# A change to a kernel

A Trainium2 kernel in raw Bass. Each change is traced through the code before it is run; then its result is given, and at the end why.

## The inputs

From the reference program:

~~~python
kernel_name = 'mk_adaln_ffn_d4_seqx_r8_746b77'
~~~

The reference program's inputs, by name, type and shape:

~~~text
x: float32 [64, 32, 512]
itok_B_8_3872: int32 [64]
itok_B_1_14: int32 [64]
itok_B_0_7: int32 [64]
itok_B_9_3973: int32 [64]
L0_cond_log_dt: float32 [32]
L0_cond_C: float32 [32, 64, 2]
L0_cond_log_A_real: float32 [32, 64]
L0_cond_A_imag: float32 [32, 64]
L0_cond_D: float32 [32]
L0_ffn_weight_fp8: float8_e4m3fn [512, 512]
L0_ffn_weight_scale: float32 [1]
L1_cond_weight: float32 [16, 512, 512]
L1_ffn_w1: float32 [1376, 512]
L1_ffn_w2: float32 [1376, 512]
L1_ffn_w3: float32 [512, 1376]
L2_cond_W: float32 [512, 512]
L2_cond_Wr: float32 [8, 512]
L2_cond_A: float32 [8, 16, 512]
L2_cond_B: float32 [8, 512, 16]
L2_ffn_Wq: float32 [64, 512]
L2_ffn_Wr: float32 [48, 64]
L2_ffn_aux_keys: float32 [128, 64]
L2_ffn_aux_values: float32 [128, 512]
L2_ffn_Wvd: float32 [32, 512]
L2_ffn_Wvu: float32 [512, 32]
L2_ffn_Wu1: float32 [128, 512]
L2_ffn_bu1: float32 [128]
L2_ffn_Wu2: float32 [1, 128]
L2_ffn_bu2: float32 [1]
L2_ffn_gate_w1: float32 []
L2_ffn_gate_bias: float32 []
L2_ffn_log_rel: float32 [128]
L3_cond_conv_w: float32 [1, 1, 5]
L3_ffn_W: float32 [512, 512]
L3_ffn_b: float32 [512]
L3_ffn_A: float32 [512, 32]
L3_ffn_Bmat: float32 [32, 512]
L3_ffn_LiMEs: float32 [8, 32]
~~~

## The kernel

This version passes the check below. Parts that the changes do not touch are left out, as marked.

~~~python
import numpy as np
import concourse.bass as bass
from concourse import mybir
from contextlib import ExitStack
f32 = mybir.dt.float32
f16 = mybir.dt.float16
bf16 = mybir.dt.bfloat16
i32 = mybir.dt.int32
u8 = mybir.dt.uint8
u16 = mybir.dt.uint16
ALU = mybir.AluOpType
ACT = mybir.ActivationFunctionType
AX = mybir.AxisListType
P = 128
NB, S, D = 64, 32, 512
TOK = NB * S
DC = D // P
TB = 4
TW = TOK // TB
NT = TW // P
TT = TOK // P
MODES = 64
LA, LC = 16, 32
# ... lines 24 to 27 left out
ADAPT = 16
GB = 4
GX = 3
GA = 3
NGR = (NB + ADAPT * (GB - 1)) // GB
HID = 1376
HCH = [min(P, HID - P * c) for c in range((HID + P - 1) // P)]
NH = len(HCH)
E, R = 8, 16
BOT, RDIM, NSLOT, VB = 64, 48, 128, 32
RANK = 32
# ... lines 39 to 41 left out
CMULT = LC + LA
# ... lines 43 to 47 left out
BOUNDS = ((NF4[:-1] + NF4[1:]) * np.float32(0.5)).astype(np.float32)
STEPS = (NF4[1:] - NF4[:-1]).astype(np.float32)
STEEP = 2.0 ** 40
ROUND = float(1.5 * 2 ** 23)
LOG2E = float(np.log2(np.e))
LN2_HI = float(np.float32(0.693359375))
LN2_LO = float(np.log(2.0) - 0.693359375)
TWO_PI = 2 * np.pi
PI_A = float(np.float32(6.28125))
PI_B = float(np.float32(np.round((TWO_PI - 6.28125) * 2 ** 21) / 2 ** 21))
PI_C = float(np.float32(TWO_PI - 6.28125 - PI_B))
C_ID = 0
C_MUL = C_ID + P
C_IOTA = C_MUL + CMULT
# ... lines 62 to 68 stand in the diff
    c[:, C_MUL:C_MUL + CMULT] = np.concatenate([np.arange(LC), LC * np.arange(LA)])
    c[:, C_IOTA:C_IOTA + P] = np.arange(P)
# ... lines 71 to 77 stand in the diff
    ctx = ExitStack()
    with ctx:
        def sb(name, shape, dt=f32):
            return ctx.enter_context(nc.sbuf_tensor(name, shape, dt))
        ps = ctx.enter_context(nc.psum_tensor("ps", [P, 8, 512], f32))
        kpad = nc.dram_tensor("kpad", [S, KROW], f32, kind="Internal")
        xkeep = nc.dram_tensor("xkeep", [P, DC, TOK], f32, kind="Internal")
        X = sb("X", [P, DC, TOK])
        Yp = sb("Yp", [P, DC * TOK + GB * S])
# ... lines 87 to 102 left out
        both = [wf[:, wl0 + o * 2 * HL:wl0 + (o + 1) * 2 * HL] for wf, o in ((w1f, 0), (w1f, 1), (w1f, 2), (w2f, 0))]
        rest = w2f[:, wl0 + 2 * HL:wl0 + 2 * HL + DC * 2 * HR].rearrange("p (k m h) -> p k m h", k=DC, m=2)
        cst = sb("cst", [P, C_COLS])
        ident = cst[:, C_ID:C_ID + P]
        ones = sb("ones", [P, P])
# ... lines 108 to 113 left out
        NTR = LC + 2 * LA
        trig = w1f[:, 0:S * NTR].rearrange("p (h m) -> p h m", h=S)
        dec = w1f[:, S * NTR:S * (NTR + CMULT)].rearrange("p (h m) -> p h m", h=S)
        whole = w2f[:, 0:S * NTR].rearrange("p (h m) -> p h m", h=S)
        n0 = S * NTR
        pc = w2f[:, n0:n0 + S * LA].rearrange("p (h m) -> p h m", h=S)
        pq = w2f[:, n0 + S * LA:n0 + 2 * S * LA].rearrange("p (h m) -> p h m", h=S)
        n0 += 2 * S * LA
        HQ = S // 4
# ... lines 123 to 125 left out
        sm = w2f[:, n0:n0 + 32 * S].rearrange("p (k h) -> p k h", h=S)
# ... lines 127 to 145 left out
        oneh = sb("oneh", [NB, NB + ADAPT + 1])
# ... lines 147 to 165 left out
        avT = yf[:, 0:512].rearrange("p (c o) -> p c o", c=DC)
        wvd = yf[:, 512:640].rearrange("p (c o) -> p c o", c=DC)
        aT = yf[0:RANK, 640:1152]
# ... lines 169 to 190 left out
        sg = [yf[:, (DC * TOK // TW - 2 + i) * TW:(DC * TOK // TW - 1 + i) * TW] for i in range(2)]
        in_y = [yf[:, i * TW:(i + 1) * TW] for i in range(DC * TOK // TW - 2)]
        in_x = [X[:, i // TB, i % TB * TW:(i % TB + 1) * TW] for i in range(DC * TB)]
        in_t = [tf[:, i * TW:(i + 1) * TW] for i in range(4)]
        UPS = ([(tb, c) for c in range(NH - 3) for tb in range(TB - 1)] +
# ... lines 196 to 201 stand in the diff
        for i, n in enumerate(UPS):
            if i >= T_FIRST:
                slots[n] = in_t.pop(0)
            elif n[0] == 0:
                slots[n] = in_y.pop(0)
            elif n[0] == 1 or n[0] == 2 and n[1] < DC * TB - NH:
                slots[n] = in_x.pop(0)
                kept_x.append(n)
            elif n[0] == 2 and n[1] < NH - 3:
# ... lines 211 to 214 left out
        NP, KH, OH = TB // 2, (NH - 1) // 2, DC // 2
        PRODUCTS = [(kind, o) for kind in "1263754" for o in range(OH)]
        NPROD = len(PRODUCTS)
# ... lines 218 to 243 left out
        X_FIRST = min(UPS.index(n) for n in kept_x)
# ... lines 245 to 291 left out
        lv = sb("lv", [P, TT])
        lvs = sb("lvs", [P, 2])
        lrn = sb("lrn", [P, TT])
# ... lines 295 to 301 stand in the diff
                p_prep a_v1 p_v2 p_lg d_gl a_ge d_gate p_ha a_ha p_gx d_hg p_c2 a_c2 g_xc
                p_tr d_st p_q a_q p_gup a_gu p_lr a_lr p_sc d_am a_pr a_lv p_lv a_sg d_un a_gt
                d_pn p_pt a_pt p_aux d_x3 p_za a_zt d_yd d_ys a_yg d_gex p_gb a_g d_zg p_sl d_mx g_mx d_lg3 a_e3 d_th a_mk
# ... lines 305 to 307 left out
        UNITS = [(1, c) for c in range(NH)] + [(3, q) for q in range(4)]
        NU = len(UNITS)
        LEV = len(BOUNDS)
# ... lines 311 to 317 left out
        QB = np.cumsum([0] + [2 if k == 1 else (NH + 3) // 4 for k, _ in UNITS]).tolist()
# ... lines 319 to 327 left out
        def normed(eng, u):
            if u == 0:
                eng.wait_ge(s["g_nrm"], 1)
            else:
                eng.wait_ge(s["d_nrm"], u)
# ... lines 333 to 353 left out
        def quant_dests(u):
            kind, c = UNITS[u]
# ... lines 356 to 370 left out
            for m, c0 in enumerate(range(0, NH, 4)):
                k = min(4, NH - c0)
                whole = sum(HCH[c0 + i] == P for i in range(k))
                src = ps[:, QBANK[n + m], :].rearrange("p (c r) -> p c r", c=4)
                pairs = [(W3T[:, c0:c0 + whole, rows], src[:, 0:whole, :])]
                if whole < k:
                    r = HCH[c0 + k - 1]
# ... lines 378 to 383 stand in the diff
            return 2 * OH * p + OH * ["M1", "C10"].index(name) + o + 1
        def tok(tb):
            return slice(tb * TW, (tb + 1) * TW)
        def tile(tb, t):
            return slice(tb * TW + t * P, tb * TW + (t + 1) * P)
# ... lines 389 to 394 stand in the diff
            sp.dma_start(cst[:, :], A["const"]).then_inc(s["l_cst"], 16)
            for i, r in enumerate(halves):
                sp.dma_start(sm[r, 3 + i, :], A["C_re"]).then_inc(s["l_s5"], 16)
                sp.dma_start(sm[r, 4 - i, :], A["C_im"]).then_inc(s["l_s5"], 16)
            sp.dma_start(leni[:, 0, :], A["len0"].partition_broadcast(P)).then_inc(s["l_len"], 16)
# ... lines 400 to 405 stand in the diff
                             ).then_inc(s["l_dsk"], 16)
            for c in range(DC):
                sp.dma_start(uc[:, c, :], A["xconv"][c]).then_inc(s["l_u"], 16)
            def load_unit(u):
                kind, c = UNITS[u]
                if u >= 2:
                    sp.wait_ge(s["m_ready"], 15 * (u - 1))
# ... lines 413 to 415 left out
                if kind == 1:
# ... lines 417 to 419 left out
                else:
                    g, q = c // 2, c % 2
                    o = q * (2 * HID - HALF)
                    for k in range(2):
                        cols = slice(k * HALF // 2, (k + 1) * HALF // 2)
# ... lines 425 to 433 stand in the diff
            kv = kpad.ap()
            sp.wait_ge(s["d_zp0"], 1)
            sp.dma_start(kv[:, 0:PAD], zpad).then_inc(s["l_kpz"], 16)
            kr = kv[:, PAD:KROW].rearrange("h (a c) -> a h c", a=LA)
            sp.wait_ge(s["d_k"], 1)
            for q in range(4):
                sp.dma_start(kr[:, q * HQ:(q + 1) * HQ, :], ksb[q * 32:q * 32 + LA, :, :]).then_inc(s[f"l_kp{q}"], 16)
            sp.wait_ge(s["l_kpz"], 16)
            for g in range(HG):
# ... lines 443 to 445 left out
                if g * GH % HQ == 0:
                    sp.wait_ge(s[f"l_kp{g * GH // HQ}"], 16)
# ... lines 448 to 456 left out
            def keep(tb):
                sp.wait_ge(s["d_x1"], (tb + 1) * DC)
                sp.dma_start(xkeep.ap()[:, :, tok(tb)], X[:, :, tok(tb)]).then_inc(s["l_keep"], 16)
            def load_adapter(a):
                w = a % NWS
                if w == 2:
                    sp.dma_start(w3f[:, 2 * DC * D:2 * DC * D + (DC - 1) * D].rearrange("p (c o) -> p c o", c=DC - 1),
                                 A["wa"][a][0:(DC - 1) * P, :].rearrange("(c p) o -> p c o", p=P)).then_inc(s["l_wa2"], 16)
                    sp.dma_start(wb, A["wa"][a][(DC - 1) * P:, :]).then_inc(s["l_wa2"], 16)
# ... lines 466 to 496 left out
            sp.wait_ge(s["m_ready"], 15 * NU)
            for dst, name in ((l2a, "l2a"), (l2u, "wu1"), (l2q, "wq")):
                sp.dma_start(dst, A[name].rearrange("(c p) o -> p c o", p=P)).then_inc(s["l_late"], 16)
            sp.dma_start(l2b, A["l2b"]).then_inc(s["l_late"], 16)
            sp.wait_ge(s["p_qt"], QB[NU])
            sp.wait_ge(s["p_gu"], TB * NH)
            sp.dma_start(l2w, A["l2w"].rearrange("(c p) o -> p c o", p=P)).then_inc(s["l_late"], 16)
            sp.dma_start(wvu, A["wvu"]).then_inc(s["l_late"], 16)
            sp.wait_ge(s["p_down"], done_step(1, "1", OH - 1))
            sp.wait_ge(s["d_mix"], MIX["T1", 1])
            sp.wait_ge(s["l_keep"], 16 * TB)
            for tb in range(TB):
                sp.dma_start(X[:, :, tok(tb)], xkeep.ap()[:, :, tok(tb)]).then_inc(s["l_back"], 16)
            sp.wait_ge(s["p_down"], done_step(1, "5", OH - 1))
            sp.dma_start(wz[:, :, ZA:YM], A["l3a"].rearrange("(c p) o -> p c o", p=P)).then_inc(s["l_l3"], 16)
# ... lines 512 to 514 left out
            sp.wait_ge(s["p_down"], NP * NPROD)
            sp.dma_start(l3w, A["l3w"].rearrange("(c p) o -> p c o", p=P)).then_inc(s["l_l3w"], 16)
            sp.wait_ge(s["a_zt"], TB)
            sp.wait_ge(s["d_ys"], 1)
            for oc in range(DC):
                sp.dma_start(zq[oc * RANK:(oc + 1) * RANK, :], zt[ZA:YM, :]).then_inc(s["l_zq"], 16)
# ... lines 521 to 525 left out
        @block.gpsimd
        def _(pool):
            nc.gpsimd.memset(sm[:, 5, :], 0.0).then_inc(s["g_dsk"], 1)
# ... lines 529 to 550 stand in the diff
                             (kk[BOT:BOT + 1, 0:NSLOT], A["log_rel"].partition_broadcast(1)),
                             (bu1[:, :], A["bu1"].rearrange("(n a) -> n a", a=1)), (wu2[:, :], A["wu2"]),
                             (gsc[:, 0:1], A["gate_w1"].partition_broadcast(P)),
# ... lines 554 to 559 left out
                pool.dma_start(dst, src).then_inc(s["l_sml"], 16)
            for q in range(2):
                pool.dma_start(lim[q * 32:q * 32 + E, :], A["lim"]).then_inc(s["l_sml"], 16)
# ... lines 563 to 569 stand in the diff
            nc.gpsimd.tensor_copy(kdk[:, :, 0], sm[:, 5, 0:HQ]).then_inc(s["g_dsk"], 1)
            h, w = unit_shape(0)
            pool.wait_ge(s["d_rmx"], 1)
            r = raw[0:h, 0, 0:w].rearrange("p (n k) -> p n k", k=BLK)
            nc.gpsimd.tensor_tensor(r, r, rmax[0:h, 0:w // BLK].unsqueeze(2).to_broadcast([h, w // BLK, BLK]),
                                    ALU.mult).then_inc(s["g_nrm"], 1)
            pool.wait_ge(s["d_ord"], 1)
            g0 = GX + GA
            first = [pool.value_load(order[0:1, g0 + i:g0 + i + 1], min_val=0, max_val=NB - 1) for i in range(14)]
            pool.wait_ge(s["d_x1"], TB * DC)
            pool.sem_inc(s["g_xs"], g0 - GB + 1)
            for i, b in enumerate(first):
                pool.tensor_copy(Y[:, :, (g0 + i) * S:(g0 + i + 1) * S], X[:, :, bass.ds(b * S, S)]).then_inc(s["g_xs"], 1)
            with pool.Fori((g0 + 14) // 4, NB // 4) as t:
                bs = [pool.value_load(order[0:1, bass.ds(t * 4 + i, 1)], min_val=0, max_val=NB - 1) for i in range(4)]
# ... lines 585 to 590 stand in the diff
                with pool.Fori(0, TW // S // 4) as t:
                    bs = [pool.value_load(order[0:1, bass.ds(t * 4 + (tb * (TW // S) + i), 1)], min_val=0, max_val=NB - 1)
                          for i in range(4)]
                    for i, b in enumerate(bs):
                        pool.tensor_tensor(X[:, :, bass.ds(b * S, S)], X[:, :, bass.ds(b * S, S)],
                                           fo[tb][:, :, bass.ds(t * (4 * S) + i * S, S)], ALU.add
                                           ).then_inc(s["g_x2"], 1)
            pool.wait_ge(s["p_down"], done_step(1, "5", OH - 1))
            nc.gpsimd.memset(wz[:, :, 2 * E:ZA], 0.0).then_inc(s["g_pad"], 1)
            pool.wait_ge(s["a_w16"], 1)
            nc.gpsimd.tensor_copy(wz[:, :, E:2 * E], w16[:, :, :]).then_inc(s["g_pad"], 1)
# ... lines 602 to 605 left out
                                        ).then_inc(s["g_xc"], 1)
            pool.wait_ge(s["d_mx"], 1)
            nc.gpsimd.partition_all_reduce(gm2, mx2, P, bass.bass_isa.ReduceOp.absmax).then_inc(s["g_mx"], 1)
# ... lines 609 to 624 stand in the diff
            nc.scalar.activation(v1, ps[0:VB, 7, 192:192 + NSLOT], ACT.Copy).then_inc(s["a_v1"], 1)
            nc.scalar.activation(w16[:, :, :], ps[:, 7, 320:320 + DC * E].rearrange("p (c e) -> p c e", c=DC),
                                 ACT.Copy).then_inc(s["a_w16"], 1)
            act.wait_ge(s["p_rke"], 1)
            nc.scalar.activation(kk[0:BOT, 0:NSLOT], ps[0:BOT, 7, 352:352 + NSLOT], ACT.Copy).then_inc(s["a_kk"], 1)
            def level(m):
# ... lines 631 to 633 left out
                if m >= 2:
                    act.wait_ge(s["m_used"], m - 1)
                nc.scalar.activation(above[0:h, m % 2, 0:w], raw[0:h, u % 2, 0:w], ACT.Relu,
                                     scale=STEEP, bias=cst[0:h, C_BND + i:C_BND + i + 1]).then_inc(s["m_ready"], 1)
            def evac_quant(u):
                for m, pairs in enumerate(quant_dests(u)):
                    act.wait_ge(s["p_qt"], QB[u] + m + 1)
# ... lines 641 to 656 left out
            for i, b in enumerate(first):
                act.activation(Y[:, :, (GX + i) * S:(GX + i + 1) * S], X[:, :, bass.ds(b * S, S)], ACT.Copy
                               ).then_inc(s["a_xs"], 1)
            evac_quant(1)
            for a in range(ADAPT):
                for k in parts_of(K_AD, a, K_FFN0[-1]):
                    level(k)
                lo, hi = bounds[a:a + 2]
                with act.If(lo < hi), act.Fori(lo, hi) as g:
# ... lines 666 to 668 left out
                    act.activation(Up[:, :, bass.ds(t * S, GB * S)],
                                   gslot[:, bass.ds(g % NG, 1), :, :].rearrange("p a c n -> p (a c) n"),
                                   ACT.Copy).then_inc(s["ad_out"], 1)
                for u in turns_ad(a):
                    evac_quant(u)
            def layer1_out(p):
                for o in range(OH):
                    act.wait_ge(s["p_down"], done_step(p, "1", o))
                    if p:
                        act.wait_ge(s["d_mix"], MIX["U3", p - 1, o])
                    nc.scalar.activation(u1[o], ps[:, BANK1["1"] + o, :], ACT.Copy).then_inc(s["a_out1"], 1)
                for o in range(OH):
                    act.wait_ge(s["p_c10"], OH * p + o + 1)
                    if p:
                        act.wait_ge(s["d_mix"], MIX["T4", p])
                    nc.scalar.activation(fo[2 * p + 1][:, OH + o, :], ps[:, BANK1["c"] + o, :], ACT.Copy).then_inc(s["a_out1"], 1)
            for n, (tb, c) in enumerate(UPS):
                h = HCH[c]
                for k in parts_of(K_UP, n, AD_LAST):
# ... lines 688 to 703 stand in the diff
            act.wait_ge(s["p_v2"], 1)
            nc.scalar.activation(v2, ps[:, 7, :], ACT.Copy).then_inc(s["a_v2"], 1)
            nc.scalar.activation(v2T, ps[:, 5, :].rearrange("p (c k) -> p c k", c=DC), ACT.Copy).then_inc(s["a_v2"], 1)
            act.wait_ge(s["d_x2"], NB)
            act.wait_ge(s["g_x2"], NB // 2)
            def logits(tb):
                act.wait_ge(s["p_lgt"], tb + 1)
                if tb:
                    act.wait_ge(s["p_lg"], tb)
                nc.scalar.activation(lgT, ps[:, 1, 0:P], ACT.Copy).then_inc(s["a_lgt"], 1)
            def rank_in(tb):
# ... lines 715 to 717 left out
                nc.scalar.activation(ha, ps[:, 0, :], ACT.Copy).then_inc(s["a_ha"], 1)
                act.wait_ge(s["d_gl"], tb + 1)
                nc.scalar.activation(ge, ge, ACT.Exp).then_inc(s["a_ge"], 1)
            logits(0)
            rank_in(0)
            act.wait_ge(s["p_va"], 1)
            nc.scalar.activation(va, ps[:, 3, 0:P], ACT.Copy).then_inc(s["a_va"], 1)
            for tb in range(TB):
# ... lines 726 to 728 left out
                nc.scalar.activation(Y[:, :, tok(tb)], ps[:, 4:8, :], ACT.Copy).then_inc(s["a_c2"], 1)
# ... lines 730 to 735 left out
                nc.scalar.activation(qT[0:BOT, TW // 2:], ps[BOT:, 1, 0:TW // 2], ACT.Copy).then_inc(s["a_q"], 1)
# ... lines 737 to 739 left out
                nc.scalar.activation(lrn[:, tb * NT:(tb + 1) * NT], ps[:, 5, 0:NT], ACT.Copy).then_inc(s["a_lr"], 1)
# ... lines 741 to 753 left out
            def turned(tb):
                act.wait_ge(s["p_pt"], tb + 1)
                nc.scalar.activation(PT[:, tok(tb)], ps[:, 4 + tb % 2, :], ACT.Copy).then_inc(s["a_pt"], 1)
            def slices(tb):
                act.wait_ge(s["p_za"], tb + 1)
                nc.scalar.activation(zt[:, tok(tb)], ps[0:YM, tb, :], ACT.Copy).then_inc(s["a_zt"], 1)
# ... lines 760 to 767 left out
            for tb in range(TB):
                act.wait_ge(s["p_gb"], tb + 1)
                nc.scalar.activation(G[:, tok(tb)], ps[:, tb % 2, :], ACT.Copy).then_inc(s["a_g"], 1)
            act.wait_ge(s["d_lg3"], 1)
            nc.scalar.activation(pr3, lg3, ACT.Exp).then_inc(s["a_e3"], 1)
            act.wait_ge(s["d_th"], 1)
            nc.scalar.activation(mk3, mk3, ACT.Sigmoid, scale=2.0).then_inc(s["a_mk"], 1)
            act.wait_ge(s["p_wt"], 1)
            nc.scalar.activation(wT, ps[0:64, 0, :], ACT.Copy).then_inc(s["a_wt"], 1)
        @block.tensor
# ... lines 778 to 796 stand in the diff
            nc.tensor.transpose(ps[0:RDIM, 7, 128:128 + BOT], rq48[:, :], ident[0:BOT, 0:BOT])
            for c in range(DC):
                mm(ps[0:VB, 7, 192:192 + NSLOT], wvd[:, c, :], avT[:, c, :], c == 0, c == DC - 1)
            for c in range(DC):
                last = mm(ps[:, 7, 320 + c * E:320 + (c + 1) * E], aT[:, c * P:(c + 1) * P], limT[:, :], True, True)
            last.then_inc(s["p_prep"], 1)
            pe.wait_ge(s["a_rk"], 2)
# ... lines 804 to 809 stand in the diff
                n = QB[u]
                acc = acc_of(u)
                groups = []
                if kind == 1:
# ... lines 814 to 822 left out
                for m, group in enumerate(groups):
                    if free_bank(n + m):
                        pe.wait_ge(s["a_qt"], free_bank(n + m))
                    elif n + m < 2:
                        pe.wait_ge(s["d_k"], 1)
                        pe.wait_ge(s["a_kk"], 1)
# ... lines 829 to 832 left out
                    last.then_inc(s["p_qt"], 1)
            pe.wait_ge(s["l_u"], 16 * DC)
# ... lines 835 to 867 left out
            for a in range(ADAPT):
                lo, hi = bounds[a:a + 2]
                pe.wait_ge(s[f"l_wa{a % NWS}"], WSINC[a % NWS] * (a // NWS + 1))
                with pe.If(lo < hi), pe.Fori(lo, hi) as g:
                    t = pe.value_load(order[0:1, bass.ds(g + (NB + ADAPT + 1), 1)], min_val=0, max_val=NB - 1)
                    pe.wait_ge(s["d_xs"], GX)
                    pe.wait_ge(s["a_xs"], GA)
                    pe.wait_ge(s["ad_out"], g + 1)
                    pe.wait_ge(s["g_xs"], t + 1)
                    for oc in range(DC):
                        for c in range(DC):
                            last = mm(gslot[:, bass.ds(g % NG, 1), oc, :].rearrange("p a n -> p (a n)"),
                                      WS[a % NWS][c][:, oc * P:(oc + 1) * P],
                                      Yp[:, bass.ds(t * S + c * TOK, GB * S)], c == 0, c == DC - 1)
# ... lines 882 to 884 left out
            pe.wait_ge(s["ad_out"], hi + NG)
            def up(n):
                tb, c = UPS[n]
                h = HCH[c]
# ... lines 889 to 895 stand in the diff
                            for m in (1, 0):
                                for j in range(2):
                                    o = (2 * (1 - m) + j) * HR
                                    mm(ps[o:o + HR, 2 + n % 2, :], rest[:, k, m, :], Up[:, k, tok(tb + j)], k == 0, k == DC - 1)
                    for k in range(DC):
                        last = mm(ps[:, n % 2, :], both[k], Up[:, k, tok(tb)], k == 0, k == DC - 1)
                    last.then_inc(s["p_gu"], 1)
                    return
                for wf, bk in ((w1f, n % 2), (w2f, 2 + n % 2)):
                    for k in range(DC):
                        last = mm(ps[0:h, bk, :], chunk(wf, c)[:, k, :], Up[:, k, tok(tb)], k == 0, k == DC - 1)
                last.then_inc(s["p_gu"], 1)
            def step(p, kind, o):
                lo, hi = 2 * p, 2 * p + 1
                oc, oh = slice(o * P, (o + 1) * P), slice((OH + o) * P, (OH + o + 1) * P)
                rest = None
# ... lines 912 to 918 stand in the diff
                        pe.wait_ge(s["a_out1"], out_done("C10", p - 1, o))
                    terms = [(A12[:, k, oc], H[lo, KH + k]) for k in range(KH)]
                    rest = (oc, lo)
                elif kind == "6":
                    if p:
                        pe.wait_ge(s["d_mix"], MIX["C21", p - 1, o])
                    pe.wait_ge(s["d_mix"], MIX["T2", p])
# ... lines 926 to 932 stand in the diff
                    pe.wait_ge(s["d_mix"], MIX["C11", p, o])
                    mm(ps[:, BANK1["c"] + o, :], W3T[0:HCH[-1], NH - 1, oh], H[hi, NH - 1][0:HCH[-1], :], True, True
                       ).then_inc(s["p_c10"], 1)
                    pe.wait_ge(s["a_out1"], out_done("M1", p, o))
                    pe.wait_ge(s["d_mix"], MIX["T3", p])
                    terms = [(A21[:, k, oc], H[hi, k]) for k in range(KH)]
                elif kind == "5":
                    pe.wait_ge(s["d_mix"], MIX["U1", p, o])
                    terms = [(S1[:, k, oc], T1[k]) for k in range(KH)]
                else:
                    pe.wait_ge(s["d_mix"], MIX["C22", p, o])
# ... lines 944 to 952 left out
            def prepare_values():
                pe.wait_ge(s["l_late"], 16 * 6)
                pe.wait_ge(s["a_out1"], out_done("C10", NP - 1, OH - 1))
                pe.wait_ge(s["d_mix"], MIX["U2", NP - 1, OH - 1])
                mm(ps[:, 7, :], v1, wvu, True, True)
                for c in range(DC):
                    last = mm(ps[:, 5, c * NSLOT:(c + 1) * NSLOT], wvu[:, c * P:(c + 1) * P], v1, True, True)
                last.then_inc(s["p_v2"], 1)
            for n in range(TB * NH):
                up(n)
                for u in turns_up(n):
                    turn_unit(u)
            pe.wait_ge(s["a_qt"], QB[NU])
# ... lines 966 to 973 stand in the diff
                if tb >= 2:
                    pe.wait_ge(s["a_q"], tb - 1)
                for c in range(DC):
                    for t in range(NT):
                        last = mm(ps[32 * t:32 * t + E, 1, 0:P], l2r[:, c, :], X[:, c, tile(tb, t)], c == 0, c == DC - 1)
                last.then_inc(s["p_lgt"], 1)
            def rank_in(tb):
                for c in range(DC):
                    last = mm(ps[:, 0, :], l2a[:, c, :], X[:, c, tok(tb)], c == 0, c == DC - 1)
                last.then_inc(s["p_ha"], 1)
            def turn_logits(tb):
                pe.wait_ge(s["a_lgt"], tb + 1)
# ... lines 986 to 997 left out
            for tb in range(TB):
                for oc in range(DC):
# ... lines 1000 to 1006 left out
                    else:
                        pe.wait_ge(s["a_kk"], 1)
                        pe.wait_ge(s["a_v2"], 2)
                    for c in range(DC):
                        mm(ps[:, 4 + oc, :], l2w[:, c, oc * P:(oc + 1) * P], X[:, c, tok(tb)], c == 0, False)
                if tb == 0:
                    pe.wait_ge(s["d_wz"], 2)
                    pe.wait_ge(s["l_l3"], 16)
                    pe.wait_ge(s["g_pad"], 2)
                    for c in range(DC):
                        last = mm(ps[:, 3, 0:P], v2T[:, c, :], wz[:, c, :], c == 0, c == DC - 1)
                    last.then_inc(s["p_va"], 1)
# ... lines 1019 to 1040 left out
                pe.wait_ge(s["a_lgt"], min(tb + 2, TB))
# ... lines 1042 to 1050 left out
                for t in range(NT):
                    if t == 0:
                        pe.wait_ge(s["d_st"], NT * tb) if tb else pe.wait_ge(s["a_va"], 1)
# ... lines 1054 to 1061 left out
                pe.wait_ge(s["d_ak"], 1)
# ... lines 1063 to 1071 left out
            def slices_aux(tb):
                pe.wait_ge(s["a_pt"], tb + 1)
                mm(ps[:, tb, :], va, PT[:, tok(tb)], False, True).then_inc(s["p_za"], 1)
# ... lines 1075 to 1084 left out
            mm(ps[:, 5, 8:9], ones[:, :], lvs[:, 0:1], True, True).then_inc(s["p_lv"], 1)
# ... lines 1086 to 1128 left out
            def lift(n):
# ... lines 1130 to 1132 left out
                mm(ps[:, BANKS3[n % 8], :], bm4[g, :], zq[g, tok(tb)], False, True).then_inc(s["p_o"], 1)
# ... lines 1134 to 1165 left out
        def _(dve):
# ... lines 1167 to 1178 left out
            V.memset(ones[:, :], 1.0).then_inc(s["d_ones"], 1)
            V.memset(zpad, 0.0).then_inc(s["d_zp0"], 1)
            V.memset(ps[:, 6, 0:HQ * LC], 0.0).then_inc(s["d_kz"], 1)
            dve.wait_ge(s["l_s4"], 48)
# ... lines 1183 to 1201 left out
            root = pair(7)
            dve.wait_ge(s["l_aim"], 32)
            V.tensor_tensor(pair(17), root, twice(6), ALU.mult).then_inc(s["d_ang"], 1)
            dve.wait_ge(s["d_ang"], 1)
# ... lines 1206 to 1210 left out
            V.tensor_scalar(f_, b_, float(1 / TWO_PI), None, ALU.mult).then_inc(s["d_ang"], 1)
            dve.wait_ge(s["d_ang"], 2)
            dve.wait_ge(s["l_cst"], 16)
# ... lines 1214 to 1218 left out
            V.scalar_tensor_tensor(out=whole, in0=whole, scalar=ROUND, in1=trig, op0=ALU.subtract, op1=ALU.subtract
                                   ).then_inc(s["d_ang"], 1)
# ... lines 1221 to 1225 left out
            dve.wait_ge(s["a_ang"], 2)
# ... lines 1227 to 1231 left out
            dve.wait_ge(s["g_c"], 5)
            tt(pair(28), twice(24), pair(26), ALU.mult)
            tt(pair(30), twice(25), pair(26), ALU.mult)
            tt(sm[:, 14, :], sm[:, 31, :], sm[:, 28, :], ALU.subtract)
            tt(sm[:, 15, :], sm[:, 29, :], sm[:, 30, :], ALU.add)
            tt(pair(30), pair(14), twice(2), ALU.mult)
            al, be = sm[:, 30, :], sm[:, 31, :]
            dve.wait_ge(s["a_ang"], 3)
# ... lines 1240 to 1246 stand in the diff
            V.tensor_tensor(ksb, ps[:, 6, 0:HQ * LC].rearrange("p (h c) -> p h c", c=LC), kdk, ALU.add).then_inc(s["d_k"], 1)
            dve.wait_ge(s["l_ids"], 32)
            link(V.tensor_copy(idc[:, :], idc_i[:, :]))
            link(V.tensor_copy(keyr[:, :], idr_i[:, :]))
            ts(idc[:, :], idc[:, :], 0.0, float(ADAPT - 1), ALU.max, ALU.min)
            ts(keyr[:, :], keyr[:, :], 0.0, float(ADAPT - 1), ALU.max, ALU.min)
            stt(keyc[:, :], idc[:, :], float(NB), cst[0:NB, C_PCOL:C_PCOL + 1], ALU.mult, ALU.add)
            stt(keyr[:, :], keyr[:, :], float(NB), cst[0:NB, C_IOTA:C_IOTA + NB], ALU.mult, ALU.add)
# ... lines 1255 to 1257 left out
            V.tensor_scalar(oneh[:, NB:], cst[0:NB, C_IOTA:C_IOTA + ADAPT + 1], idc[:, 0:1], None, ALU.is_gt
                            ).then_inc(s["d_oneh"], 1)
            def start_unit(u):
# ... lines 1261 to 1270 left out
                V.reciprocal(rmax[0:h, 0:nb], rmax[0:h, 0:nb]).then_inc(s["d_rmx"], 1)
                dve.wait_ge(s["d_rmx"], u + 1)
                if u == 0:
                    return
                V.tensor_tensor(r, r, rmax[0:h, 0:nb].unsqueeze(2).to_broadcast([h, nb, BLK]), ALU.mult
                                ).then_inc(s["d_nrm"], 1)
                normed(dve, u)
            def level(m):
# ... lines 1279 to 1284 left out
                if i == 0 and banks_before(u):
                    dve.wait_ge(s["p_qt"], banks_before(u))
                if i == 5 and u + 1 < NU:
                    start_unit(u + 1)
                dve.wait_ge(s["m_ready"], m + 1)
                src = above[0:h, m % 2, 0:w]
                if i == 0:
                    V.tensor_scalar(ac, src, float(STEPS[0]), float(NF4[0]), ALU.min, ALU.add
                                    ).then_inc(s["m_used"], 1)
                else:
                    V.scalar_tensor_tensor(out=ac, in0=src, scalar=float(STEPS[i]), in1=ac,
                                           op0=ALU.min, op1=ALU.add).then_inc(s["m_used"], 1)
                dve.wait_ge(s["m_used"], m + 1)
# ... lines 1298 to 1310 left out
            dve.wait_ge(s["l_w0"], 32)
# ... lines 1312 to 1316 left out
            dve.wait_ge(s["p_ord"], 1)
# ... lines 1318 to 1339 left out
            dve.wait_ge(s["l_len"], 32)
# ... lines 1341 to 1347 left out
            dve.wait_ge(s["l_x"], 16 * TB)
# ... lines 1349 to 1358 left out
            for i, b in enumerate(first):
                dve.tensor_copy(Y[:, :, i * S:(i + 1) * S], X[:, :, bass.ds(b * S, S)]).then_inc(s["d_xs"], 1)
            dve.wait_ge(s["d_conv"], HG)
            for c in range(DC):
                link(V.tensor_scalar(mnat[:, c, :], lenf[:, 1, :], cst[:, C_L + c:C_L + c + 1], None, ALU.is_gt))
            for a in range(ADAPT):
                for k in parts_of(K_AD, a, K_FFN0[-1]):
                    level(k)
# ... lines 1367 to 1383 stand in the diff
                        V.tensor_tensor(slots[tb + j, c][HL:h, :], sg[n % 2][o, :], ps[o, 2 + n % 2, :], ALU.mult)
                V.tensor_tensor(slots[tb, c][0:HL, :], sg[n % 2][HL:2 * HL, :], ps[HL:2 * HL, n % 2, :], ALU.mult
                                ).then_inc(s["d_h"], 1)
# ... lines 1387 to 1393 stand in the diff
               lan[:, :].unsqueeze(2).to_broadcast([P, TT, E]), ALU.is_equal)
            ts(lbias[:, :, :], lbias[:, :, :], 5.0, None, ALU.mult, ALU.bypass)
            link(V.tensor_copy(ilen[hi64, 0:1], lc_i[hi64, :]))
            link(V.reciprocal(ilen[hi64, 1:2], ilen[hi64, 0:1]))
            for q in range(2):
                g = slice(q * 32, q * 32 + E)
                link(V.tensor_copy(lim4[g, :].rearrange("p (a r) -> p a r", a=DC), lim[g, :].unsqueeze(1).to_broadcast([E, DC, RANK])))
# ... lines 1401 to 1408 left out
            def mix(o, a, b, op):
                V.tensor_tensor(o, a, b, op).then_inc(s["d_mix"], 1)
            def sums1(p):
                lo, hi = 2 * p, 2 * p + 1
                if p:
                    dve.wait_ge(s["p_down"], done_step(p - 1, "5", OH - 1))
                for k in range(KH):
                    mix(T1[k], H[hi, k], H[lo, k], ALU.subtract)
                dve.wait_ge(s["d_mix"], MIX["T1", p])
# ... lines 1418 to 1422 left out
            def sums4(p):
                dve.wait_ge(s["p_down"], done_step(p, "2", OH - 1))
                dve.wait_ge(s["d_mix"], MIX["T2", p])
# ... lines 1426 to 1429 left out
            def first_sums(p):
                for o in range(OH):
                    dve.wait_ge(s["a_out1"], out_done("M1", p, o))
                    dve.wait_ge(s["p_down"], done_step(p, "2", o))
                    mix(fo[2 * p][:, o, :], u1[o], read("2", o), ALU.add)
            def middle_sums(p):
                for o in range(OH):
                    dve.wait_ge(s["p_down"], done_step(p, "6", o))
                    dve.wait_ge(s["d_mix"], MIX["C11", p, o])
                    mix(u1[o], u1[o], read("6", o), ALU.add)
                load_places(TB - 2 + p)
                for o in range(OH):
                    dve.wait_ge(s["p_down"], done_step(p, "7", o))
                    dve.wait_ge(s["d_mix"], MIX["U1", p, o])
                    mix(fo[2 * p][:, OH + o, :], u1[o], read("7", o), ALU.add)
            def last_sums(p, o):
                c12, c22 = fo[2 * p + 1][:, o, :], fo[2 * p + 1][:, OH + o, :]
                dve.wait_ge(s["p_down"], done_step(p, "5", o))
                dve.wait_ge(s["a_out1"], out_done("C10", p, o))
                dve.wait_ge(s["d_mix"], MIX["U2", p, o])
                mix(c12, u1[o], read("5", o), ALU.add)
                mix(c22, c22, fo[2 * p][:, OH + o, :], ALU.add)
# ... lines 1452 to 1458 stand in the diff
            dve.wait_ge(s["d_mix"], MIX["S1"])
            mix(S2, S1, A11, ALU.subtract)
            sums1(0)
            mix(S4a, A12[:, 0:KH - 2, :], S2[:, 0:KH - 2, :], ALU.subtract)
            mix(S4b, A12[:, KH - 2:, :], S2[:, KH - 2:, :], ALU.subtract)
            first_sums(0)
            sums4(0)
            mix(A21, A11, A21, ALU.subtract)
# ... lines 1467 to 1472 left out
            for o in range(OH):
                dve.wait_ge(s["p_down"], done_step(0, "4", o))
# ... lines 1475 to 1480 left out
            dve.wait_ge(s["d_mix"], MIX_N)
            dve.wait_ge(s["l_back"], 16 * TB)
# ... lines 1483 to 1485 left out
            for o in range(OH):
                dve.wait_ge(s["p_down"], done_step(1, "4", o))
                add_back(TB - 2, slice(OH + o, OH + o + 1), ps[:, BANK1["4"] + o:BANK1["4"] + o + 1, :])
            dve.wait_ge(s["g_x2"], NB // 2)
# ... lines 1490 to 1495 left out
            V.tensor_scalar(akT[0:BOT, :], akT[0:BOT, :], float(BOT ** -0.5), None, ALU.mult).then_inc(s["d_ak"], 1)
# ... lines 1497 to 1517 left out
            V.tensor_copy(wz[:, :, YM:], mnat[:, :, :]).then_inc(s["d_wz"], 1)
            dve.wait_ge(s["l_l3w"], 16)
            V.tensor_copy(wz[:, :, 0:E], l3w[:, :, 0:E]).then_inc(s["d_wz"], 1)
            for tb in range(TB):
# ... lines 1522 to 1534 left out
                if tb == TB - 1:
                    V.tensor_copy(lvs[:, 1:2], ones[:, 0:1]).then_inc(s["d_st"], 1)
# ... lines 1537 to 1673 left out
    arrays, A = {}, {}
# ... lines 1675 to 1677 left out
        A[name] = nc.dram_tensor(f"in_{name}", a.shape, _mybir.dt.from_np(a.dtype), kind="ExternalInput").ap()
# ... lines 1679 to 1682 left out
~~~

## The check

Each version is built for the chip and then run in the instruction-level simulator with its race detector on. The run must end, and the outputs must be finite and agree with the reference within bounds. A version can fail by a data race, a semaphore race, a deadlock, NaN or inf, wrong values, a read of memory that it has not written, or a refusal by the build. The simulator fills memory that was never written with NaN and refuses most reads of bytes that still belong to an earlier tile.

## Change 1, to the kernel above

~~~diff
--- before.py
+++ after.py
@@ -62,7 +62,8 @@
 C_L = C_IOTA + P
 C_PCOL = C_L + DC
 C_BND = C_PCOL + 1
-C_COLS = C_BND + len(BOUNDS)
+C_NEG = C_BND + len(BOUNDS)
+C_COLS = C_NEG + CMULT
 def constants():
     c = np.zeros((P, C_COLS), np.float32)
     c[:, C_ID:C_ID + P] = np.eye(P)
@@ -71,7 +72,8 @@
     p = np.arange(P)[:, None]
     c[:, C_L:C_L + DC] = np.arange(DC) * P + p
     c[:, C_PCOL] = np.arange(P)
-    c[:, C_BND:] = -BOUNDS * np.float32(STEEP)
+    c[:, C_BND:C_NEG] = -BOUNDS * np.float32(STEEP)
+    c[:, C_NEG:] = -c[:, C_MUL:C_MUL + CMULT]
     diag = (np.arange(NB)[:, None] == (np.arange(TOK) // S)[None, :]).astype(np.float32)
     return c, diag
 def build(nc, A, out):
@@ -196,6 +198,7 @@
                [(tb, c) for c in range(NH - 3, NH) for tb in range(TB - 2)] +
                [(TB - 2, c) for c in range(NH - 3, NH)] + [(TB - 1, NH - 1)] + [(TB - 1, c) for c in range(NH - 1)])
         in_u = [Up[:, i % DC, i // DC * TW:(i // DC + 1) * TW] for i in range((TB - 1) * DC)]
+        PLAIN = [i for i, (tb, c) in enumerate(UPS) if c < NH - 1]
         U_FIRST = [1 + max(UPS.index((tb, c)) for c in range(NH)) for tb in range(TB - 1)]
         T_FIRST = TB * NH - 2
         slots, kept_x = {}, []
@@ -295,7 +298,7 @@
         den = sb("den", [P, TT])
         gq = sb("gq", [P, 6, TT])
         s = {}
-        for n in """l_zq g_xs a_xs d_nrm m_ready m_used g_nrm d_xs p_w16 a_rk a_v2 p_rke a_kk g_pad d_wz p_va a_va p_lgt a_lgt l_l3 a_w16 d_w16 d_ak d_rmx g_x2 l_cst l_s4 l_s5 l_w0 l_u l_x l_len l_ids l_kpz l_kp0 l_kp1 l_kp2 l_kp3 l_dsk g_dsk d_kz l_keep l_back l_strip0 l_strip1 l_strip2 l_strip3 l_strip4 l_raw0 l_raw1 l_wa0 l_wa1 l_wa2 l_wa3 l_late l_prep l_l3w p_c10 d_mix a_out1 l_aim g_dec g_c
+        for n in """l_zq g_xs a_xs d_nrm m_ready m_used g_nrm d_xs p_w16 a_rk a_v2 p_rke a_kk g_pad d_wz p_va a_va p_lgt a_lgt l_l3 a_w16 d_w16 d_ak d_rmx g_x2 l_cst l_s4 l_s5 l_w0 l_u l_x l_len l_ids l_kpz l_kp0 l_kp1 l_kp2 l_kp3 l_dsk g_dsk d_kz l_keep l_back l_strip0 l_strip1 l_strip2 l_strip3 l_strip4 l_raw0 l_raw1 l_wa0 l_wa1 l_wa2 l_wa3 l_late l_prep l_l3w l_aim g_dec g_c p_c10 d_mix a_out1 a_up g_h
                 l_sml l_diag l_bm l_out d_sl
                 v_step d_ones d_zp0 d_ang a_ang d_pp p_k d_k d_w0 p_conv d_conv p_ffn0 d_x1
                 d_oneh p_ord d_ord p_ad ad_out  d_dq p_qt a_qt p_gu a_silu d_h p_down d_x2
@@ -378,6 +381,13 @@
                     pairs.append((W3T[0:r, c0 + k - 1, rows], src[0:r, k - 1, :]))
                 out_.append(pairs)
             return out_
+        def plain_to(n):
+            return sum(i <= n for i in PLAIN)
+        def product_done(eng, n):
+            if plain_to(n):
+                eng.wait_ge(s["g_h"], plain_to(n))
+            if n + 1 - plain_to(n):
+                eng.wait_ge(s["d_h"], n + 1 - plain_to(n))
         def done_step(p, kind, o):
             return NPROD * p + PRODUCTS.index((kind, o)) + 1
         def out_done(name, p, o):
@@ -389,6 +399,7 @@
         @block.sync
         def _(sp):
             halves = [slice(half * MODES, (half + 1) * MODES) for half in range(2)]
+            sp.dma_start(sm[halves[0], 1, :], A["log_A_real"]).then_inc(s["l_s4"], 16)
             sp.dma_start(sm[:, 0, :], A["log_dt"].partition_broadcast(P)).then_inc(s["l_s4"], 16)
             for r in halves:
                 sp.dma_start(sm[r, 8, :], A["A_imag"]).then_inc(s["l_aim"], 16)
@@ -400,6 +411,9 @@
             sp.dma_start(leni[:, 1, :], A["len3"].partition_broadcast(P)).then_inc(s["l_len"], 16)
             sp.dma_start(w0u, A["w0"].bitcast(u8).rearrange("(c p) o -> p c o", p=P)).then_inc(s["l_w0"], 16)
             sp.dma_start(wsc[:, :], A["w0scale"].partition_broadcast(P)).then_inc(s["l_w0"], 16)
+            sp.dma_start(avT, A["avT"].rearrange("(c p) o -> p c o", p=P)).then_inc(s["l_prep"], 16)
+            sp.dma_start(wvd, A["wvd"].rearrange("(c p) o -> p c o", p=P)).then_inc(s["l_prep"], 16)
+            sp.dma_start(aT, A["l3aT"]).then_inc(s["l_prep"], 16)
             sp.wait_ge(s["g_dsk"], 1)
             for q in range(4):
                 sp.dma_start(sm[q * 32:q * 32 + 1, 5, 0:HQ], A["Dskip"][q * HQ:(q + 1) * HQ].rearrange("(a h) -> a h", a=1)
@@ -425,9 +439,6 @@
                         sp.dma_start(slot[:, cols], A["w3"][g * P:(g + 1) * P, o + cols.start:o + cols.stop]
                                      ).then_inc(got, 16)
             load_unit(0)
-            sp.dma_start(avT, A["avT"].rearrange("(c p) o -> p c o", p=P)).then_inc(s["l_prep"], 16)
-            sp.dma_start(wvd, A["wvd"].rearrange("(c p) o -> p c o", p=P)).then_inc(s["l_prep"], 16)
-            sp.dma_start(aT, A["l3aT"]).then_inc(s["l_prep"], 16)
             def load_x(tb):
                 sp.dma_start(X[:, :, tok(tb)], A["xT"].rearrange("(c p) n -> p c n", p=P)[:, :, tok(tb)]).then_inc(s["l_x"], 16)
             load_x(0)
@@ -529,22 +540,6 @@
             nc.gpsimd.memset(kdk, 0.0).then_inc(s["g_dsk"], 1)
             pool.dma_start(idc_i[:, :], A["ids"].rearrange("(n a) -> n a", a=1)).then_inc(s["l_ids"], 16)
             pool.dma_start(idr_i[:, :], A["ids"].partition_broadcast(NB)).then_inc(s["l_ids"], 16)
-            pool.wait_ge(s["l_cst"], 16)
-            pool.wait_ge(s["d_ang"], 1)
-            nc.gpsimd.tensor_tensor(dec, sm[:, 17, :].unsqueeze(2).to_broadcast([P, S, CMULT]),
-                                    cst[:, C_MUL:C_MUL + CMULT].unsqueeze(1).to_broadcast([P, S, CMULT]),
-                                    ALU.mult).then_inc(s["g_dec"], 1)
-            pool.wait_ge(s["l_s5"], 64)
-            pool.wait_ge(s["l_aim"], 32)
-            pool.wait_ge(s["g_dec"], 1)
-            nc.gpsimd.tensor_scalar(sm[MODES:P, 3, :], sm[MODES:P, 3, :], -1.0, None, ALU.mult).then_inc(s["g_c"], 1)
-            pool.wait_ge(s["g_c"], 1)
-            root = sm[:, 7:9, :]
-            nc.gpsimd.tensor_tensor(sm[:, 20:22, :], sm[:, 3:4, :].to_broadcast([P, 2, S]), root, ALU.mult).then_inc(s["g_c"], 1)
-            nc.gpsimd.tensor_tensor(sm[:, 22:24, :], sm[:, 4:5, :].to_broadcast([P, 2, S]), root, ALU.mult).then_inc(s["g_c"], 1)
-            pool.wait_ge(s["g_c"], 3)
-            nc.gpsimd.tensor_tensor(sm[:, 24, :], sm[:, 20, :], sm[:, 23, :], ALU.subtract).then_inc(s["g_c"], 1)
-            nc.gpsimd.tensor_tensor(sm[:, 25, :], sm[:, 21, :], sm[:, 22, :], ALU.add).then_inc(s["g_c"], 1)
             for dst, src in ((l2r[:, :, :], A["wr"].rearrange("(c p) o -> p c o", p=P)), (rq48[:, :], A["wrq"]),
                              (akT[0:BOT, :], A["akT"]),
                              (akT[BOT:BOT + 1, :], A["log_rel"].partition_broadcast(1)),
@@ -563,7 +558,20 @@
             for q in range(4):
                 src = A["lang"][q]
                 pool.dma_start(lan_i[q * S:(q + 1) * S, :], src.partition_broadcast(S)).then_inc(s["l_sml"], 16)
-            pool.wait_ge(s["a_ang"], 4)
+            pool.wait_ge(s["l_s5"], 64)
+            pool.wait_ge(s["l_aim"], 32)
+            pool.wait_ge(s["d_ang"], 1)
+            pool.wait_ge(s["g_dsk"], 2)
+            nc.gpsimd.tensor_scalar(sm[MODES:P, 3, :], sm[MODES:P, 3, :], -1.0, None, ALU.mult).then_inc(s["g_c"], 1)
+            pool.wait_ge(s["g_c"], 1)
+            root = sm[:, 7:9, :]
+            nc.gpsimd.tensor_tensor(sm[:, 20:22, :], sm[:, 3:4, :].to_broadcast([P, 2, S]), root, ALU.mult).then_inc(s["g_c"], 1)
+            nc.gpsimd.tensor_tensor(sm[:, 22:24, :], sm[:, 4:5, :].to_broadcast([P, 2, S]), root, ALU.mult).then_inc(s["g_c"], 1)
+            pool.wait_ge(s["g_c"], 3)
+            nc.gpsimd.tensor_tensor(sm[:, 24, :], sm[:, 20, :], sm[:, 23, :], ALU.subtract).then_inc(s["g_c"], 1)
+            nc.gpsimd.tensor_tensor(sm[:, 25, :], sm[:, 21, :], sm[:, 22, :], ALU.add).then_inc(s["g_c"], 1)
+            pool.wait_ge(s["g_dec"], S)
+            pool.wait_ge(s["a_ang"], 3)
             nc.gpsimd.tensor_tensor(trig[:, :, 0:LC], trig[:, :, 0:LC], dec[:, :, 0:LC], ALU.mult).then_inc(s["g_dec"], 1)
             pool.wait_ge(s["l_dsk"], 64)
             pool.wait_ge(s["g_dsk"], 2)
@@ -585,6 +593,9 @@
                 for i, b in enumerate(bs):
                     pool.tensor_copy(Y[:, :, bass.ds(t * (4 * S) + i * S, S)], X[:, :, bass.ds(b * S, S)]).then_inc(s["g_xs"], 1)
             nc.gpsimd.memset(Yp[:, DC * TOK:], 0.0).then_inc(s["g_xs"], GB)
+            for n in PLAIN:
+                pool.wait_ge(s["a_up"], plain_to(n))
+                nc.gpsimd.tensor_tensor(slots[UPS[n]], slots[UPS[n]], sg[n % 2], ALU.mult).then_inc(s["g_h"], 1)
             pool.wait_ge(s["l_back"], 16 * TB)
             for tb in range(TB - 2):
                 pool.wait_ge(s["d_mix"], MIX["C21" if tb == 0 else "C12", 0, OH - 1])
@@ -609,16 +620,17 @@
         NSML = 16 * 21
         @block.scalar
         def _(act):
-            for half in range(2):
-                act.dma_start(sm[half * MODES:(half + 1) * MODES, 1, :], A["log_A_real"]).then_inc(s["l_s4"], 16)
+            act.dma_start(sm[MODES:P, 1, :], A["log_A_real"]).then_inc(s["l_s4"], 16)
+            act.wait_ge(s["l_cst"], 16)
+            act.wait_ge(s["d_ang"], 1)
+            for h in range(S):
+                nc.scalar.activation(dec[:, h, :], cst[:, C_NEG:C_NEG + CMULT], ACT.Exp, scale=sm[:, 17, h:h + 1]).then_inc(s["g_dec"], 1)
             act.wait_ge(s["d_ang"], 2)
             turn1 = float(np.float32(2 * 3.1415925))
             nc.scalar.activation(sm[:, 11, :], sm[:, 10, :], ACT.Sin, scale=turn1).then_inc(s["a_ang"], 1)
             nc.scalar.activation(sm[:, 12, :], sm[:, 10, :], ACT.Sin, scale=turn1 / 2).then_inc(s["a_ang"], 1)
             act.wait_ge(s["d_ang"], 3)
             nc.scalar.activation(trig, whole, ACT.Sin, scale=-turn1).then_inc(s["a_ang"], 1)
-            act.wait_ge(s["g_dec"], 1)
-            nc.scalar.activation(dec, dec, ACT.Exp, scale=-1.0).then_inc(s["a_ang"], 1)
             act.wait_ge(s["p_prep"], 1)
             nc.scalar.activation(rk, ps[0:RDIM, 7, 0:NSLOT], ACT.Copy, scale=float(RDIM ** -0.5)).then_inc(s["a_rk"], 1)
             nc.scalar.activation(wrn, ps[0:RDIM, 7, 128:128 + BOT], ACT.Copy).then_inc(s["a_rk"], 1)
@@ -688,16 +700,23 @@
                     level(k)
                 act.wait_ge(s["p_gu"], n + 1)
                 if n >= 2:
-                    act.wait_ge(s["d_h"], n - 1)
+                    product_done(act, n - 2)
+                if n == T_FIRST:
+                    act.wait_ge(s["p_qt"], QB[NU - 1])
+                if n == X_FIRST:
+                    act.wait_ge(s["l_keep"], 16 * TB)
+                    act.wait_ge(s["d_xs"], GX)
+                    act.wait_ge(s["g_xs"], NB - GB + 1)
                 if c < NH - 1:
                     nc.scalar.activation(sg[n % 2][0:h, :], ps[0:h, n % 2, :], ACT.Silu).then_inc(s["a_silu"], 1)
+                    nc.scalar.activation(slots[tb, c], ps[:, 2 + n % 2, :], ACT.Copy).then_inc(s["a_up"], 1)
                 else:
                     if tb % 2 == 0:
                         nc.scalar.activation(sg[n % 2][0:2 * HR, :], ps[2 * HR:4 * HR, 2 + n % 2, :], ACT.Silu)
                     nc.scalar.activation(sg[n % 2][HL:2 * HL, :], ps[0:HL, n % 2, :], ACT.Silu).then_inc(s["a_silu"], 1)
                 for u in turns_up(n):
                     evac_quant(u)
-            act.wait_ge(s["d_h"], TB * NH)
+            product_done(act, TB * NH - 1)
             for p in range(NP):
                 layer1_out(p)
             act.wait_ge(s["m_used"], 15 * NU)
@@ -778,19 +797,7 @@
         def _(pe):
             def mm(o, l, r, start, stop, **kw):
                 return nc.tensor.matmul(o, l, r, start=start, stop=stop, **kw)
-            pe.wait_ge(s["d_pp"], 1)
-            pe.wait_ge(s["g_dec"], 2)
-            pe.wait_ge(s["d_kz"], 1)
-            for i in range(HQ):
-                for q in range(4):
-                    h = q * HQ + i
-                    last = mm(ps[q * 32:q * 32 + LA, 6, i * LC:(i + 1) * LC], pc[:, h, :], trig[:, h, 0:LC], True, True)
-            last.then_inc(s["p_k"], 1)
             pe.wait_ge(s["l_cst"], 16)
-            pe.wait_ge(s["d_ones"], 1)
-            pe.wait_ge(s["d_oneh"], 1)
-            mm(ps[0:1, 5, 0:NB], cst[0:NB, C_PCOL:C_PCOL + 1], oneh[:, 0:NB], True, True)
-            mm(ps[0:1, 5, NB:NB + ADAPT + 1], ones[0:NB, 0:1], oneh[:, NB:], True, True).then_inc(s["p_ord"], 1)
             pe.wait_ge(s["l_sml"], NSML)
             pe.wait_ge(s["l_prep"], 48)
             mm(ps[0:RDIM, 7, 0:NSLOT], rq48[:, :], akT[0:BOT, :], True, True)
@@ -804,6 +811,19 @@
             pe.wait_ge(s["a_v1"], 1)
             pe.wait_ge(s["a_w16"], 1)
             mm(ps[0:BOT, 7, 352:352 + NSLOT], wrn, rk, True, True).then_inc(s["p_rke"], 1)
+            pe.wait_ge(s["d_pp"], 1)
+            pe.wait_ge(s["g_dec"], S + 1)
+            pe.wait_ge(s["d_kz"], 1)
+            for i in range(HQ):
+                for q in range(4):
+                    h = q * HQ + i
+                    last = mm(ps[q * 32:q * 32 + LA, 6, i * LC:(i + 1) * LC], pc[:, h, :], trig[:, h, 0:LC], True, True)
+            last.then_inc(s["p_k"], 1)
+            pe.wait_ge(s["l_cst"], 16)
+            pe.wait_ge(s["d_ones"], 1)
+            pe.wait_ge(s["d_oneh"], 1)
+            mm(ps[0:1, 5, 0:NB], cst[0:NB, C_PCOL:C_PCOL + 1], oneh[:, 0:NB], True, True)
+            mm(ps[0:1, 5, NB:NB + ADAPT + 1], ones[0:NB, 0:1], oneh[:, NB:], True, True).then_inc(s["p_ord"], 1)
             def turn_unit(u):
                 kind, c = UNITS[u]
                 pe.wait_ge(s["d_dq"], u + 1)
@@ -889,7 +909,10 @@
                 if tb == 0:
                     pe.wait_ge(s["a_qt"], QB[c + 1])
                 if n >= 2:
-                    pe.wait_ge(s["d_h"], n - 1)
+                    if n - 2 in PLAIN:
+                        pe.wait_ge(s["a_up"], plain_to(n - 2))
+                    else:
+                        pe.wait_ge(s["d_h"], n - 1 - plain_to(n - 2))
                 if c == NH - 1:
                     if tb % 2 == 0:
                         for k in range(DC):
@@ -912,7 +935,7 @@
                 if kind == "1":
                     if p:
                         pe.wait_ge(s["d_mix"], MIX["U2", p - 1, o])
-                    pe.wait_ge(s["d_h"], 1 + max(UPS.index((lo, c)) for c in range(NH)))
+                    product_done(pe, max(UPS.index((lo, c)) for c in range(NH)))
                     terms = [(A11[:, k, oc], H[lo, k]) for k in range(KH)]
                 elif kind == "2":
                     if p:
@@ -926,7 +949,7 @@
                     terms = [(S2[:, k, oc], T2[k]) for k in range(KH)]
                 elif kind == "3":
                     pe.wait_ge(s["d_mix"], MIX["C12", p - 1, o] if p else MIX["S4"])
-                    pe.wait_ge(s["d_h"], 1 + max(UPS.index((hi, c)) for c in range(NH)))
+                    product_done(pe, max(UPS.index((hi, c)) for c in range(NH)))
                     terms = [(S4[k][:, oc], H[hi, KH + k]) for k in range(KH)]
                     rest = (oc, hi)
                 elif kind == "7":
@@ -966,8 +989,7 @@
             for p in range(NP):
                 for kind, o in PRODUCTS:
                     step(p, kind, o)
-                    if done_step(p, kind, o) == NP * NPROD - 1:
-                        prepare_values()
+            prepare_values()
             pe.wait_ge(s["d_x2"], NB)
             pe.wait_ge(s["g_x2"], NB // 2)
             def logits(tb):
@@ -1240,7 +1262,7 @@
             tt(pc, trig[:, :, CMULT:], al.unsqueeze(2).to_broadcast([P, S, LA]), ALU.mult)
             tt(pq, trig[:, :, LC:CMULT], be.unsqueeze(2).to_broadcast([P, S, LA]), ALU.mult)
             tt(pc, pc, pq, ALU.add)
-            dve.wait_ge(s["a_ang"], 4)
+            dve.wait_ge(s["g_dec"], S)
             V.tensor_tensor(pc, pc, dec[:, :, LC:], ALU.mult).then_inc(s["d_pp"], 1)
             dve.wait_ge(s["p_k"], 1)
             dve.wait_ge(s["g_dsk"], 3)
@@ -1367,17 +1389,7 @@
             def hidden(n):
                 h = HCH[UPS[n][1]]
                 dve.wait_ge(s["a_silu"], n + 1)
-                if n == T_FIRST:
-                    dve.wait_ge(s["p_qt"], QB[NU - 1])
-                if n == X_FIRST:
-                    dve.wait_ge(s["l_keep"], 16 * TB)
-                    dve.wait_ge(s["a_xs"], GA)
-                    dve.wait_ge(s["g_xs"], NB - GB + 1)
                 tb, c = UPS[n]
-                if c < NH - 1:
-                    V.tensor_tensor(slots[UPS[n]][0:h, :], sg[n % 2][0:h, :], ps[0:h, 2 + n % 2, :], ALU.mult
-                                    ).then_inc(s["d_h"], 1)
-                    return
                 if tb % 2 == 0:
                     for j in range(2):
                         o = slice(j * HR, (j + 1) * HR)
@@ -1387,7 +1399,8 @@
             for n in range(TB * NH):
                 for k in parts_of(K_UP, n, AD_LAST):
                     level(k)
-                hidden(n)
+                if n not in PLAIN:
+                    hidden(n)
             dve.wait_ge(s["l_sml"], NSML)
             link(V.tensor_copy(lan[:, :], lan_i[:, :]))
             tt(lbias[:, :, :], cst[:, C_IOTA:C_IOTA + E].unsqueeze(1).to_broadcast([P, TT, E]),
@@ -1452,7 +1465,7 @@
                 dve.wait_ge(s["d_mix"], MIX["V2", p, o])
                 mix(c22, c22, read("5", o), ALU.add)
                 mix(c12, c12, read("3", o), ALU.add)
-            dve.wait_ge(s["d_h"], TB * NH)
+            product_done(dve, TB * NH - 1)
             dve.wait_ge(s["a_qt"], QB[NU])
             dve.wait_ge(s["p_gu"], TB * NH)
             mix(S1, A21, A22, ALU.add)
~~~

### Trace

1. The hunks in order.
 - Constants: `C_NEG` adds 48 columns to `cst`.
 - `PLAIN`, semaphores `a_up` and `g_h`, helpers `plain_to` and `product_done`.
 - Sync: half of `log_A_real` moves to this queue, and the three `l_prep` loads move ahead of the `g_dsk` wait.
 - Pool: the `dec` product goes, the `l_sml` loads come earlier, the `g_c` chain comes later, and a `PLAIN` product loop is added.
 - Scalar: 32 Exp rows into `dec`, an up-projection copy into `slots`, and waits taken over from Vector.
 - Tensor: prep matmuls (bank 7) go before the `p_k` matmuls (bank 6), bank waits change, and `prepare_values` goes last.
 - Vector: `hidden` runs only for the last chunk, and its waits are renamed.

2. Constants. Columns up to `C_BND` are unchanged. `c[:, C_BND:C_NEG]` is 15 wide, matching `len(BOUNDS)`. `c[:, C_NEG:]` is 48 wide and is filled from `C_MUL`, which an earlier line sets. The growth is 192 bytes per partition; the total cannot be formed from the printed lines.

3. `l_s4`: Sync gives two increments (half 0 and `log_dt`), Scalar gives one for `sm[MODES:P, 1, :]`. The sum is 48, as in `dve.wait_ge(s["l_s4"], 48)`.

4. `dec`. Old: exp(-(sm17·mul)). New: exp(sm17·(-mul)), row by row, with scale `sm[:, 17, h:h + 1]`, a [128,1] pointer that an ACTIVATE accepts. Scalar waits for `l_cst` 16 and `d_ang` 1, the latter attached to the write of `pair(17)` itself. Every row h = 0..31 is written, 48 wide. Could Vector overwrite row 17 early, now that `g_c` 5 no longer covers its reader? Printed later writes touch rows 14, 15 and 28 to 31. Vector waits `a_ang` 2 before that, and those Sin instructions follow the Exp rows on Scalar, which the Trainium skill gives as a strict FIFO engine.

5. `g_dec` has two incrementers. Scalar brings it to 32; Pool adds one only after `pool.wait_ge(s["g_dec"], S)`. So value 32 comes from Scalar alone, and the Tensor wait for 33 needs Pool's trig product. Vector's wait for 32 is met by the same 32 increments. `a_ang` now ends at 3, and both printed readers ask for 3 or fewer.

6. Does the early phase cycle? Tensor first needs `l_cst`, `l_sml` and `l_prep`. Pool issues the `l_sml` loads before its `l_s5`, `l_aim` and `d_ang` waits. Sync issues `l_prep` before its first wait. Scalar reaches `p_prep` after `d_ang` 3, which rests on loads and Vector's own work. Tensor then waits `a_rk`, `a_v1` and `a_w16`, all behind `p_prep` on Scalar, and issues `p_rke`. Next it needs `d_pp`: Vector needs `g_c` 5, `a_ang` 3 and `g_dec` 32, none of them waiting on Tensor. Vector's `d_oneh` follows `d_k`, hence `p_k`, which Tensor issues first. No cycle.

7. Memory in that phase. `avT`, `wvd` and `aT` lie in `yf` columns 0 to 1151 and are now loaded before `d_k`. Whether an early temporary lies there is in left-out lines. The printed early temporaries (`trig`, `dec`, `whole`, `pc`, `pq`, `sm`) lie in `w1f` and `w2f`. Later Y gathers on Vector follow `p_ord`, now after the prep matmuls, so the write after the read of `avT` is ordered. Prep uses bank 7, `p_k` bank 6, `p_ord` bank 5; Vector's memset is in bank 6, guarded by `d_kz`. First `turn_unit` banks still wait for `d_k` and `a_kk`.

8. The FFN order: NH = 11, HCH[0..9] = 128, HCH[10] = 96. UPS: n = 0..23 are c 0..7 for tb 0..2; 24..29 are c 8..10 for tb 0,1; 30..32 are (2,8..10); 33 is (3,10); 34..43 are (3,0..9). Non-plain n are 28, 29, 32 and 33. There are 40 plain ones.

9. Trips by hand.
 - n = 0: Scalar waits `p_gu` 1, silu from bank 0 to `sg[0]`, copy from bank 2 to the slot, `a_up` = 1. Pool waits for 1 and multiplies in place; `g_h` = 1.
 - n = 2: Tensor waits `a_up` 1, so banks 0 and 2 are free of Scalar reads. Scalar waits `g_h` 1 before reusing `sg[0]`.
 - n = 28: Vector waits `a_silu` 29, gives `d_h` 1. Tensor at n = 30: `n - 1 - plain_to(28)` = 29 − 28 = 1. Scalar at 30: `g_h` 28 and `d_h` 1.
 - n = 35: n−2 = 33, plain_to = 30, so `d_h` 4.
 - End: `g_h` 40 and `d_h` 4. All reachable.

10. Full-height copy: `slots[tb, c]` takes all 128 rows from `ps[:, 2 + n % 2, :]`, and a plain chunk writes h = 128 rows there, so no unwritten row is read. Pool's operands are all SBUF, as the skill requires of GpSimd. Its wait on `a_up` also covers the silu, issued earlier on the same FIFO.

11. X slots. First use is n = 1 = `X_FIRST`. Readers of X: the keep DMA (`l_keep`), Vector's gathers (`d_xs` 3), Scalar's own, and Pool's. Pool count: 3 + 14 + 11·4 = 61 = NB − GB + 1. The Scalar waits cover every outside reader. Vector's (1,10) write at n = 28 inherits them through `a_silu` 29.

12. T slots: `act.wait_ge(s["p_qt"], QB[NU - 1])` at n = 42. Can Scalar now block the transposes it waits for? Vector formerly made this wait after its levels for n ≤ 42, so unit NU−2 had to be dequantised by then. Scalar issues the same levels before its wait. Tensor reaches up(42) and up(43) on `a_up` of 40 and 41. What remains is `free_bank` waiting on an evacuation scheduled at n ≥ 42; `turns_up` and `free_bank` are left out, so that residue stays open.

13. Consumers. Product "1" at p = 0 uses max index 28: `g_h` 28, `d_h` 1. "3" uses 29: `d_h` 2. At p = 1: 32 gives 30 and 3; 43 gives 40 and 4. Vector waits for everything before `S1` and the T sums; Scalar before `layer1_out`.

14. `prepare_values` after the last product: it writes banks 7 and 5. The former place already came after "4" o = 0 and before "4" o = 1, and the last product must have spared bank data not yet copied. Its waits (`l_late` 96 from six loads, `a_out1`, `d_mix` U2) need nothing Tensor has yet to issue.

15. Weighing: counts agree, no wait left a reader uncovered, and no cycle shows. The riskiest new access is Scalar's copy into X slots, closed by `act.wait_ge(s["g_xs"], NB - GB + 1)` with `l_keep` and `d_xs`. Residual doubts are a deadlock at the n = 42 wait and aliasing of the early `yf` loads. The forecast is a pass.

Verdict before the run: it passes the check (chance of passing: 80 in 100).

### Result

The version passed the check. It also gave the right result on a Trainium2 chip.

## Why change 1 passed

A near version failed with a data race:

~~~text
RaceCondition: Serialization hazard (Pool instruction with Q7 core 4 writing SBUF partitions 64-79 then Pool instruction with Q7 core 0 writing SBUF partitions 64-79): the earlier instruction is Pool instruction #6 and engine Pool is only synchronized with Pool instructions through #4 when the current instruction issues; two Q7 cores both reading, or both writing, the same 16 SBUF partitions at the same time can corrupt data and hang the Pool engine (seen on trn2 hardware). Make the Pool engine wait for the earlier instruction's completion before it issues the current one.
Earlier instruction:
[cut]
~~~

From that version to this one:

~~~diff
--- before.py
+++ after.py
@@ -562,4 +562,5 @@
             pool.wait_ge(s["l_aim"], 32)
             pool.wait_ge(s["d_ang"], 1)
+            pool.wait_ge(s["g_dsk"], 2)
             nc.gpsimd.tensor_scalar(sm[MODES:P, 3, :], sm[MODES:P, 3, :], -1.0, None, ALU.mult).then_inc(s["g_c"], 1)
             pool.wait_ge(s["g_c"], 1)
~~~

The easiest place to break is Pool's moved `tensor_scalar` on `sm[MODES:P, 3, :]`. That operand starts at partition 64, so Q7 core 0 handles partitions 64-79. The memsets of `sm[:, 5, :]` and `kdk` come just before it among Pool's printed compute instructions. For an operand starting at partition 0, core 4 handles those same partitions.

The old code put the full-height `dec` product between them and held the `tensor_scalar` with `pool.wait_ge(s["g_dec"], 1)`. That product came after the memsets on Pool, so the wait for its completion kept the memsets clear of the `tensor_scalar`. The change removes both the product and that wait. The loads that now stand there are DMAs, and `l_s5`, `l_aim` and `d_ang` are not counted by any Pool memset.

`pool.wait_ge(s["g_dsk"], 2)` restores the order, because each memset adds one to `g_dsk`. The near version lacks only this line. Its message names Pool instruction #6, with core 4 writing 64-79, then core 0, with Pool synchronized only through #4. Instruction #6 is likely the `kdk` memset; the message is cut before naming the pair.

The rule comes from the message. The Trainium skill's GPSIMD page agrees that consecutive Pool instructions are no barrier between cores. The later full-height products wait for `g_c` 1.

The trace in hindsight. No step reached the deciding line. Step 1 mentions only that the `g_c` chain comes later, and no step tests `pool.wait_ge(s["g_dsk"], 2)` or Pool's core map, although step 15 forecasts a pass.

Step 12 is false in its numbers if read as semaphore values: "`a_up` of 40 and 41". The waits there are `plain_to(40)` = 37 and `plain_to(41)` = 38, and `a_up` ends at 40. The counts in steps 8, 9, 11 and 13 recompute correctly.

Steps 7 and 12 left doubts on left-out lines: aliasing of the early `yf` loads and the wait at n = 42. Step 14 guessed that the last product spares banks 5 and 7. The simulator pass settles these for the simulator; the chip run shows a right result there.

To carry over. When a removed or moved Pool instruction takes its wait with it, check that Pool waits for earlier Pool instructions before one whose operand starts at another partition, since different Q7 cores may then touch the same 16 partitions.
